# A change to a kernel

A Trainium2 kernel in Tile for eight cores. Each change is traced through the code before it is run; then its result is given, and at the end why.

## The reference

~~~python
import numpy as np
import jax
import jax.numpy as jnp
def _softmax(x, axis=-1):
    return jax.nn.softmax(x, axis=axis)
def _gelu(x):
    return jax.nn.gelu(x, approximate=True)
def _silu(x):
    return jax.nn.silu(x)
def _sigmoid(x):
    return jax.nn.sigmoid(x)
def _layernorm(x, axis=-1, eps=1e-05):
    m = jnp.mean(x, axis=axis, keepdims=True)
    v = jnp.var(x, axis=axis, keepdims=True)
    return (x - m) / jnp.sqrt(v + eps)
def _scatter_add(tgt, idx, src, axis=0):
    return tgt.at[idx].add(src)
def _segment_sum(src, seg, n):
    return jax.ops.segment_sum(src, seg, n)
kernel_name = 'mk_seq_preln_d1_jaxref_r8_823598'
def setup_float32(seed: int=0):
    np.random.seed(seed)
    _w = jnp.asarray
    def _L0_attn_setup():
        import jax, jax.numpy as jnp
        import numpy as np
        B, S, D = (2, 256, 128)
        N_HEADS, N_KV_HEADS = (16, 4)
        HEAD_DIM = D // N_HEADS
        KV_GROUPS = N_HEADS // N_KV_HEADS
        ROPE_BASE = 10000.0
        def _apply_rope(t, cos, sin):
            t1, t2 = jnp.split(t, 2, axis=-1)
            return jnp.concatenate([t1 * cos - t2 * sin, t1 * sin + t2 * cos], axis=-1)
        key = jax.random.key(0)
        ks = jax.random.split(key, 5)
        s = 0.02
        return {'x': jax.random.normal(ks[0], (B, S, D), dtype=jnp.float32), 'wq': jax.random.normal(ks[1], (D, D), dtype=jnp.float32) * s, 'wk': jax.random.normal(ks[2], (D, N_KV_HEADS * HEAD_DIM), dtype=jnp.float32) * s, 'wv': jax.random.normal(ks[3], (D, N_KV_HEADS * HEAD_DIM), dtype=jnp.float32) * s, 'wo': jax.random.normal(ks[4], (D, D), dtype=jnp.float32) * s}
    _L0_attn_in = _L0_attn_setup()
    def _L0_ffn_setup():
        import jax, jax.numpy as jnp
        import numpy as np
        B, S, H, E, K, I = (1, 64, 128, 16, 4, 128)
        ALPHA, LIMIT = (1.702, 7.0)
        key = jax.random.key(0)
        ks = jax.random.split(key, 7)
        return {'hidden_states': jax.random.normal(ks[0], (B, S, H), jnp.float32), 'router_w': jax.random.normal(ks[1], (H, E), jnp.float32) * 0.02, 'router_b': jax.random.normal(ks[2], (E,), jnp.float32) * 0.02, 'gate_up_proj': jax.random.normal(ks[3], (E, H, 2 * I), jnp.float32) * 0.02, 'gate_up_bias': jax.random.normal(ks[4], (E, 2 * I), jnp.float32) * 0.02, 'down_proj': jax.random.normal(ks[5], (E, I, H), jnp.float32) * 0.02, 'down_bias': jax.random.normal(ks[6], (E, H), jnp.float32) * 0.02}
    _L0_ffn_in = _L0_ffn_setup()
    _d = {'L0_attn_x': _L0_attn_in['x'], 'L0_attn_wq': _L0_attn_in['wq'], 'L0_attn_wk': _L0_attn_in['wk'], 'L0_attn_wv': _L0_attn_in['wv'], 'L0_attn_wo': _L0_attn_in['wo'], 'L0_ffn_router_w': _L0_ffn_in['router_w'], 'L0_ffn_router_b': _L0_ffn_in['router_b'], 'L0_ffn_gate_up_proj': _L0_ffn_in['gate_up_proj'], 'L0_ffn_gate_up_bias': _L0_ffn_in['gate_up_bias'], 'L0_ffn_down_proj': _L0_ffn_in['down_proj'], 'L0_ffn_down_bias': _L0_ffn_in['down_bias']}
    _x0 = _d['L0_attn_x']
    _d['L0_attn_x'] = jax.random.normal(jax.random.fold_in(jax.random.key(0), 1), (8, 512, 128), dtype=_x0.dtype)
    del _x0
    return _d
def reference_float32(L0_attn_x, L0_attn_wq, L0_attn_wk, L0_attn_wv, L0_attn_wo, L0_ffn_router_w, L0_ffn_router_b, L0_ffn_gate_up_proj, L0_ffn_gate_up_bias, L0_ffn_down_proj, L0_ffn_down_bias):
    def _L0_attn_ref(x, wq, wk, wv, wo):
        import jax, jax.numpy as jnp
        import numpy as np
        B, S, D = (2, 256, 128)
        N_HEADS, N_KV_HEADS = (16, 4)
        HEAD_DIM = D // N_HEADS
        KV_GROUPS = N_HEADS // N_KV_HEADS
        ROPE_BASE = 10000.0
        def _apply_rope(t, cos, sin):
            t1, t2 = jnp.split(t, 2, axis=-1)
            return jnp.concatenate([t1 * cos - t2 * sin, t1 * sin + t2 * cos], axis=-1)
        Bx, Sx, Dx = x.shape
        q = (x @ wq).reshape(Bx, Sx, N_HEADS, HEAD_DIM)
        k = (x @ wk).reshape(Bx, Sx, N_KV_HEADS, HEAD_DIM)
        v = (x @ wv).reshape(Bx, Sx, N_KV_HEADS, HEAD_DIM)
        half = HEAD_DIM // 2
        inv_freq = 1.0 / ROPE_BASE ** (jnp.arange(0, half, dtype=jnp.float32) / half)
        pos = jnp.arange(Sx, dtype=jnp.float32)
        ang = pos[:, None] * inv_freq[None, :]
        cos = jnp.cos(ang)[:, None, :]
        sin = jnp.sin(ang)[:, None, :]
        q = _apply_rope(q, cos, sin)
        k = _apply_rope(k, cos, sin)
        k = jnp.broadcast_to(k[:, :, None, :, :], (Bx, Sx, KV_GROUPS, N_KV_HEADS, HEAD_DIM)).reshape(Bx, Sx, N_HEADS, HEAD_DIM)
        v = jnp.broadcast_to(v[:, :, None, :, :], (Bx, Sx, KV_GROUPS, N_KV_HEADS, HEAD_DIM)).reshape(Bx, Sx, N_HEADS, HEAD_DIM)
        scale = 1.0 / jnp.sqrt(jnp.float32(HEAD_DIM))
        scores = jnp.einsum('bshd,bthd->bhst', q, k) * scale
        causal = jnp.tril(jnp.ones((Sx, Sx), dtype=bool))
        scores = jnp.where(causal[None, None, :, :], scores, jnp.float32(-jnp.inf))
        attn = jax.nn.softmax(scores, axis=-1)
        out = jnp.einsum('bhst,bthd->bshd', attn, v).reshape(Bx, Sx, Dx)
        return out @ wo
    def _L0_ffn_ref(hidden_states, router_w, router_b, gate_up_proj, gate_up_bias, down_proj, down_bias):
        import jax, jax.numpy as jnp
        import numpy as np
        B, S, H, E, K, I = (1, 64, 128, 16, 4, 128)
        ALPHA, LIMIT = (1.702, 7.0)
        b, s, h = hidden_states.shape
        x = hidden_states.reshape(-1, h)
        logits = x @ router_w + router_b
        topv, topi = jax.lax.top_k(logits, K)
        topw = jax.nn.softmax(topv, axis=-1)
        one_hot = (topi[..., None] == jnp.arange(E)).astype(topw.dtype)
        scores = jnp.einsum('tk,tke->te', topw, one_hot)
        gu = jnp.einsum('th,ehf->tef', x, gate_up_proj) + gate_up_bias
        gate = jnp.minimum(gu[..., ::2], LIMIT)
        up = jnp.clip(gu[..., 1::2], -LIMIT, LIMIT)
        glu = gate * jax.nn.sigmoid(gate * ALPHA)
        act = (up + 1.0) * glu
        expert_out = jnp.einsum('tei,eih->teh', act, down_proj) + down_bias
        out = jnp.einsum('te,teh->th', scores, expert_out)
        return out.reshape(b, s, h)
    x = L0_attn_x
    x = x + _L0_attn_ref(_layernorm(x, axis=-1), L0_attn_wq, L0_attn_wk, L0_attn_wv, L0_attn_wo)
    x = x + _L0_ffn_ref(_layernorm(x, axis=-1), L0_ffn_router_w, L0_ffn_router_b, L0_ffn_gate_up_proj, L0_ffn_gate_up_bias, L0_ffn_down_proj, L0_ffn_down_bias)
    return x
_drawn_inputs = setup_float32
def setup_float32(seed=0):
    import zlib
    import numpy as np
    out = dict(_drawn_inputs(seed))
    spreads = {}
    factors = {'L0_attn_wq': 8.0,
     'L0_attn_wk': 8.0,
     'L0_attn_wv': 8.0,
     'L0_attn_wo': 8.0,
     'L0_ffn_router_w': 3.801,
     'L0_ffn_router_b': 8.0,
     'L0_ffn_gate_up_proj': 4.154,
     'L0_ffn_gate_up_bias': 8.0,
     'L0_ffn_down_proj': 4.079,
     'L0_ffn_down_bias': 5.573}
    for name, (base, spread) in spreads.items():
        noise = np.random.default_rng([zlib.crc32(name.encode()), seed]).standard_normal(out[name].shape)
        drawn = base * np.exp(spread * noise) if base else spread * noise
        out[name] = jnp.asarray(drawn.astype(out[name].dtype))
    for name, factor in factors.items():
        out[name] = (out[name] * factor).astype(out[name].dtype)
    return out
def setup_inputs():
    return {k: jnp.asarray(v).astype(jnp.bfloat16) for k, v in setup_float32(0).items()}
def reference(**inputs):
    out = reference_float32(**{k: v.astype(jnp.float32) for k, v in inputs.items()})
    return jax.tree.map(lambda v: v.astype(jnp.bfloat16), out)
~~~

## The kernel

This version passes the check below. Lines that stand in the diff are not repeated here, as marked.

~~~python
# ... lines 1 to 13 stand in the diff
def input_shard_spec():
    return {"L0_attn_x": (("core_a", "core_b", "hbm"), None, None)}
def _rope_table():
# ... lines 17 to 169 stand in the diff
            nc.vector.tensor_tensor(an[:], O[:, :, 0:8], rc[:].unsqueeze(2).to_broadcast([128, 16, 8]), op=A.mult)
# ... lines 171 to 178 stand in the diff
            mv = rot.tile([128, 2], F32, name="mv")
            rs = rot.tile([128, 1], F32, name="rs")
            nc.vector.bn_stats(st[:], x1[:, qb])
            nc.vector.bn_aggr(mv[:], st[:])
            nc.gpsimd.tensor_scalar(out=rs[:], in0=mv[:, 1:2], scalar1=1e-5, scalar2=None, op0=A.add)
            nc.gpsimd.tensor_tensor(rs[:], rs[:], nhalf[:, 0:1], op=A.pow)
# ... lines 185 to 199 stand in the diff
            lg = rot.tile([128, n, 16], F32, name="lg")
            k1 = rot.tile([128, n, 16], I32, name="k1")
            key = rot.tile([128, n, 16], F32, name="key")
            nc.vector.tensor_copy(lg[:].rearrange("p n e -> p (n e)"), L)
            bits = lg[:].bitcast(I32)
            nc.vector.tensor_scalar(out=k1[:], in0=bits, scalar1=31, scalar2=15, op0=A.arith_shift_right,
                                    op1=A.bitwise_and)
# ... lines 207 to 213 stand in the diff
            z = rot.tile([128, n, 16], F32, name="z")
# ... lines 215 to 334 stand in the diff
~~~

## The check

Each version is built for the chip and then run in the instruction-level simulator with its race detector on. The run must end, and the outputs must be finite and agree with the reference within bounds. A version can fail by a data race, a semaphore race, a deadlock, NaN or inf, wrong values, a read of memory that it has not written, or a refusal by the build. The simulator fills memory that was never written with NaN and refuses most reads of bytes that still belong to an earlier tile. Tile gives a tile its slot at its first write; tiles of one tag take their slots in the order in which the code first writes them, while other ready work may be reordered; a deadlock over slots is found when the kernel is built. The race detector takes semaphore waits and drains, with what follows from them, as order. Queue order serves between TensorE's matmuls and transposes, except in the row-tile case below; on another engine it does not order a compute instruction's write after an earlier compute instruction's read, whatever the distance. It also counts as data races, when nothing orders them, two engines on one PSUM bank and 32-partition quadrant, reads included; two matmuls from different row tiles of one tiling mode into one bank and quadrant; and two Pool instructions in which different Q7 cores both read or both write the same 16 partitions, the cores being counted from each operand's start partition. A wait on an engine's compute instruction covers its earlier compute instructions. Most reads of SBUF or PSUM bytes last written under another tensor's name are refused, padding included.

## Change 1, to the kernel above

~~~diff
--- before.py
+++ after.py
@@ -1,13 +1,13 @@
 from concourse import mybir, bass
 from concourse.dve_ops import TENSOR_ADD_SAT
 import numpy as np
-import ml_dtypes
 A = mybir.AluOpType
 F = mybir.ActivationFunctionType
 BF = mybir.dt.bfloat16
 F32 = mybir.dt.float32
 I32 = mybir.dt.int32
 AX = mybir.AxisListType
+E = mybir.EngineType
 SCALE = float(1.0 / np.sqrt(np.float32(8.0)))
 ALPHA = 1.702
 SILU_MAX = float(7.0 * ALPHA / (1.0 + np.exp(-7.0 * ALPHA)))
@@ -17,153 +17,174 @@
     inv = 1.0 / 10000.0 ** (np.arange(4, dtype=np.float32) / np.float32(4))
     ang = np.arange(512, dtype=np.float32)[:, None] * inv[None, :]
     c, s = np.cos(ang), np.sin(ang)
-    t = np.concatenate([c, c, s, s], axis=1).astype(np.float32)
+    t = np.concatenate([c, c, -s, s], axis=1).astype(np.float32)
     return np.ascontiguousarray(t.reshape(4, 128, 16).transpose(1, 0, 2)).reshape(128, 64)
 def kernel(tc, ins, outs):
     nc = tc.nc
     x, out = ins["L0_attn_x"], outs[0]
-    rope_d = nc.inline_tensor(_rope_table(), name="rope_tab")
-    tie_d = nc.inline_tensor(np.tile(15 - np.arange(16, dtype=np.int32), (128, 4)), name="tie_tab")
+    tab = np.concatenate([_rope_table().view(np.int32), np.tile(15 - np.arange(16, dtype=np.int32), (128, 2))], axis=1)
+    tab_d = nc.inline_tensor(np.ascontiguousarray(tab), name="const_tab")
     with tc.sbuf_pool(name="sb", bufs=1) as sb, tc.sbuf_pool(name="rot", bufs=4) as rot, \
-            tc.psum_pool(name="ps", bufs=1) as ps:
+            tc.sbuf_pool(name="ptp", bufs=6) as ptp, tc.psum_pool(name="ps", bufs=1) as ps, \
+            tc.manual_schedule(engines={E.Activation}):
         x_sb = sb.tile([128, 4, 128], BF, name="x_sb")
         win = sb.tile([128, 192], BF, name="win")
-        wall = sb.tile([128, 352], BF, name="wall")
+        wall = sb.tile([128, 272], BF, name="wall")
         wo_sb = sb.tile([128, 128], BF, name="wo_sb")
         gu_sb = sb.tile([128, 16, 256], BF, name="gu_sb")
         wd_sb = sb.tile([128, 16, 128], BF, name="wd_sb")
-        gub = sb.tile([16, 256], BF, name="gub")
-        db = sb.tile([16, 128], BF, name="db")
+        gubp = sb.tile([128, 256], BF, name="gubp")
+        dbp = sb.tile([128, 128], BF, name="dbp")
         rw = sb.tile([128, 16], BF, name="rw")
         rb = sb.tile([1, 16], BF, name="rb")
-        cs = sb.tile([128, 4, 16], F32, name="cs")
-        tie = sb.tile([128, 4, 16], I32, name="tie")
+        ctab = sb.tile([128, 96], I32, name="ctab")
         ident = sb.tile([128, 128], BF, name="ident")
         cmat = sb.tile([128, 128], BF, name="cmat")
-        sel = sb.tile([16, 16, 128], BF, name="sel")
+        ind = sb.tile([128, 4, 128], BF, name="ind")
         ones = sb.tile([1, 128], BF, name="ones")
-        bg = sb.tile([128, 16], F32, name="bg")
         bu = sb.tile([128, 16], F32, name="bu")
         nhalf = sb.tile([128, 4], F32, name="nhalf")
+        warm = sb.tile([1, 1], F32, name="warm")
         xT = sb.tile([128, 512], BF, name="xT")
-        qk = sb.tile([128, 4, 5, 4, 32], BF, name="qk")
-        vaug = sb.tile([128, 4, 4, 9], BF, name="vaug")
-        qT = sb.tile([128, 5, 512], BF, name="qT")
+        qk = [sb.tile([128, 5, 4, 32], BF, name=f"qk{j}") for j in range(4)]
+        vaug = [sb.tile([128, 4, 9], BF, name=f"vaug{j}") for j in range(4)]
+        qT = [sb.tile([128, 5, 128], BF, name=f"qT{j}") for j in range(4)]
         st1 = sb.tile([128, 4, 6], F32, name="st1")
         mv1 = sb.tile([128, 4, 2], F32, name="mv1")
-        ve1 = sb.tile([128, 4], F32, name="ve1")
         rs1 = sb.tile([128, 4], F32, name="rs1")
         csr = sb.tile([128, 4, 16], F32, name="csr")
         x1 = sb.tile([128, 4, 128], F32, name="x1")
-        xn2T = sb.tile([128, 512], BF, name="xn2T")
-        wT = sb.tile([16, 512], BF, name="wT")
-        a_sb = sb.tile([128, 2, 8, 512], BF, name="a_sb")
-        o_sb = sb.tile([128, 4, 128], BF, name="o_sb")
-        ev = [sb.tile([128, 8, 256], BF, name=f"ev{i}") for i in range(2)]
+        xn2T = [sb.tile([128, 128], BF, name=f"xn2T{j}") for j in range(4)]
+        wpad = sb.tile([128, 4, 4, 32], BF, name="wpad")
+        wT = [sb.tile([128, 128], BF, name=f"wT{j}") for j in range(4)]
+        a_sb = sb.tile([128, 4, 4, 512], BF, name="a_sb")
+        s_sb = sb.tile([128, 4, 4, 512], BF, name="s_sb")
+        act = sb.tile([128, 4, 16, 128], BF, name="act")
+        o01 = sb.tile([128, 2, 128], BF, name="o01")
+        o2 = sb.tile([128, 128], BF, name="o2")
+        o3 = sb.tile([128, 128], BF, name="o3")
+        ev01 = sb.tile([128, 8, 256], BF, name="ev01")
+        ev2 = sb.tile([128, 8, 128], BF, name="ev2")
+        ev3 = sb.tile([128, 8, 128], BF, name="ev3")
         SC = [ps.tile([128, 2, 512], F32, name=f"SC{i}") for i in range(2)]
-        PV = [ps.tile([128, 512], F32, name=f"PV{i}") for i in range(2)]
+        PVB = ps.tile([128, 512], F32, name="PVB")
         M0 = ps.tile([128, 512], F32, name="M0")
-        M1 = ps.tile([128, 512], F32, name="M1")
+        U = [ps.tile([128, 512], F32, name=f"U{i}") for i in range(2)]
+        cs = ctab[:, 0:64].bitcast(F32).rearrange("p (a b) -> p a b", a=4)
+        tie = ctab[:, 64:96].rearrange("p (a b) -> p a b", a=2)
+        nc.vector.memset(nhalf[:], -0.5)
         nc.sync.dma_start(out=x_sb[:], in_=x[0].rearrange("(j p) d -> p j d", p=128))
         nc.scalar.dma_start(out=win[:, 0:128], in_=ins["L0_attn_wq"][:, :])
         nc.scalar.dma_start(out=win[:, 128:160], in_=ins["L0_attn_wk"][:, :])
-        nc.scalar.dma_start(out=win[:, 160:192], in_=ins["L0_attn_wv"][:, :])
-        nc.sync.dma_start(out=cs[:].rearrange("p a b -> p (a b)"), in_=rope_d[:, :])
+        nc.sync.dma_start(out=win[:, 160:192], in_=ins["L0_attn_wv"][:, :])
+        nc.sync.dma_start(out=ctab[:], in_=tab_d[:, :])
+        nc.scalar.activation(out=warm[:], in_=nhalf[0:1, 0:1], func=F.Exp)
         nc.sync.dma_start(out=wo_sb[:], in_=ins["L0_attn_wo"][:, :])
         nc.sync.dma_start(out=rw[:], in_=ins["L0_ffn_router_w"][:, :])
         nc.sync.dma_start(out=rb[:], in_=ins["L0_ffn_router_b"][:].unsqueeze(0))
-        nc.sync.dma_start(out=gub[:], in_=ins["L0_ffn_gate_up_bias"][:, :])
-        nc.sync.dma_start(out=db[:], in_=ins["L0_ffn_down_bias"][:, :])
-        nc.sync.dma_start(out=tie[:].rearrange("p a b -> p (a b)"), in_=tie_d[:, :])
+        for r in range(4):
+            nc.sync.dma_start(out=gubp[32 * r:32 * r + 4, :], in_=ins["L0_ffn_gate_up_bias"][4 * r:4 * r + 4, :])
         for i in range(2):
             nc.sync.dma_start(out=gu_sb[:, 8 * i:8 * i + 8, :],
                               in_=ins["L0_ffn_gate_up_proj"][8 * i:8 * i + 8].rearrange("e h f -> h e f"))
+        for r in range(4):
+            nc.sync.dma_start(out=dbp[32 * r:32 * r + 4, :], in_=ins["L0_ffn_down_bias"][4 * r:4 * r + 4, :])
         nc.sync.dma_start(out=wd_sb[:], in_=ins["L0_ffn_down_proj"].rearrange("e h f -> h e f"))
+        nc.vector.memset(cmat[:], -1.0 / 128)
         nc.gpsimd.memset(ident[:], 0.0)
         nc.gpsimd.affine_select(out=ident[:], in_=ident[:], pattern=[[1, 128]], base=0, channel_multiplier=-1,
                                 compare_op=A.not_equal, fill=1.0)
-        nc.vector.memset(cmat[:], -1.0 / 128)
         nc.gpsimd.affine_select(out=cmat[:], in_=cmat[:], pattern=[[1, 128]], base=0, channel_multiplier=-1,
                                 compare_op=A.not_equal, fill=127.0 / 128)
-        nc.vector.memset(nhalf[:], -0.5)
-        nc.vector.memset(qk[:], 0.0)
-        nc.vector.memset(qk[:, :, 4, :, 8:9], 1.0)
-        nc.vector.memset(vaug[:, :, :, 8:9], 1.0)
+        for j in range(4):
+            nc.vector.memset(qk[j][:], 0.0)
+            nc.vector.memset(qk[j][:, 4, :, 8:9], 1.0)
+            nc.vector.memset(vaug[j][:, :, 8:9], 1.0)
+        nc.vector.memset(gubp[:], 0.0)
+        nc.vector.memset(dbp[:], 0.0)
         nc.vector.memset(ones[:], 1.0)
-        nc.vector.memset(sel[:], 0.0)
         for j in range(4):
             nc.vector.bn_stats(st1[:, j], x_sb[:, j])
             nc.vector.bn_aggr(mv1[:, j], st1[:, j])
-        nc.vector.tensor_scalar(out=ve1[:], in0=mv1[:, :, 1], scalar1=1e-5, scalar2=None, op0=A.add)
-        nc.gpsimd.tensor_tensor(rs1[:], ve1[:], nhalf[:], op=A.pow)
-        nc.gpsimd.affine_select(out=sel[:], in_=sel[:], pattern=[[1, 16], [0, 128]], base=0, channel_multiplier=-1,
-                                compare_op=A.not_equal, fill=1.0)
+            if j == 0 or j == 3:
+                lo = 0 if j == 0 else 1
+                nc.gpsimd.tensor_scalar(out=rs1[:, lo:j + 1], in0=mv1[:, lo:j + 1, 1], scalar1=1e-5, scalar2=None,
+                                        op0=A.add)
+                nc.gpsimd.tensor_tensor(rs1[:, lo:j + 1], rs1[:, lo:j + 1], nhalf[:, lo:j + 1], op=A.pow)
+        xTp = U[0][:].bitcast(BF)
+        xTq = U[1][:].bitcast(BF)
+        nc.tensor.transpose(xTp[:, 0:128], x_sb[:, 0], ident[:])
         nc.tensor.matmul(M0[:, 0:192], lhsT=cmat[:], rhs=win[:], start=True, stop=True)
-        xTp = M1[:].bitcast(BF)
-        for j in range(4):
-            nc.tensor.transpose(xTp[:, 128 * j:128 * j + 128], x_sb[:, j], ident[:])
-        nc.scalar.activation(out=wall[:, 0:192], in_=M0[:, 0:192], func=F.Copy)
-        nc.scalar.activation(out=xT[:], in_=xTp[:, 0:512], func=F.Copy)
+        for j in range(1, 4):
+            nc.tensor.transpose(xTq[:, 128 * j:128 * j + 128], x_sb[:, j], ident[:])
         m0h = M0[:, 0:160].rearrange("p (h d) -> p h d", d=8)
-        wrh = wall[:, 192:352].rearrange("p (h d) -> p h d", d=8)
-        nc.vector.tensor_scalar(out=wrh[:, :, 0:4], in0=m0h[:, :, 4:8], scalar1=-1.0, scalar2=None, op0=A.mult)
-        nc.vector.tensor_copy(wrh[:, :, 4:8], m0h[:, :, 0:4])
-        nc.vector.tensor_tensor(csr[:], cs[:], rs1[:].unsqueeze(2).to_broadcast([128, 4, 16]), op=A.mult)
-        for j in range(4):
+        wrh = wall[:, 0:240].rearrange("p (h d) -> p h d", d=12)
+        nc.scalar.activation(out=xT[:, 0:128], in_=xTp[:, 0:128], func=F.Copy)
+        nc.scalar.activation(out=wrh[:, :, 4:12], in_=m0h, func=F.Copy)
+        nc.vector.tensor_copy(wrh[:, :, 0:4], m0h[:, :, 4:8])
+        nc.vector.tensor_copy(wall[:, 240:272], M0[:, 160:192])
+        nc.scalar.activation(out=xT[:, 128:512], in_=xTq[:, 128:512], func=F.Copy)
+        nc.vector.tensor_tensor(csr[:, 0], cs[:, 0], rs1[:, 0:1].to_broadcast([128, 16]), op=A.mult)
+        def qkv(j, T, evac):
             P = SC[j // 2][:, j % 2]
-            nc.tensor.matmul(P[:, 0:352], lhsT=xT[:, 128 * j:128 * j + 128], rhs=wall[:], start=True, stop=True)
+            nc.tensor.matmul(P[:, 0:272], lhsT=xT[:, 128 * j:128 * j + 128], rhs=wall[:], start=True, stop=True)
+            Ph = P[:, 0:240].rearrange("p (h d) -> p h d", d=12)
             t1 = rot.tile([128, 20, 8], F32, name="t1")
             t2 = rot.tile([128, 20, 8], F32, name="t2")
-            nc.vector.tensor_tensor(t1[:], P[:, 0:160].rearrange("p (h d) -> p h d", d=8),
+            nc.vector.tensor_tensor(t1[:], Ph[:, :, 4:12],
                                     csr[:, j, 0:8].unsqueeze(1).to_broadcast([128, 20, 8]), op=A.mult)
-            nc.vector.tensor_tensor(t2[:], P[:, 192:352].rearrange("p (h d) -> p h d", d=8),
+            nc.vector.tensor_tensor(t2[:], Ph[:, :, 0:8],
                                     csr[:, j, 8:16].unsqueeze(1).to_broadcast([128, 20, 8]), op=A.mult)
-            nc.vector.tensor_tensor(qk[:, j].rearrange("p c g d -> p (c g) d")[:, :, 0:8], t1[:], t2[:], op=A.add)
-            nc.vector.tensor_scalar(out=vaug[:, j, :, 0:8], in0=P[:, 160:192].rearrange("p (h d) -> p h d", d=8),
+            nc.vector.tensor_tensor(qk[j][:].rearrange("p c g d -> p (c g) d")[:, :, 0:8], t1[:], t2[:], op=A.add)
+            nc.vector.tensor_scalar(out=vaug[j][:, :, 0:8], in0=P[:, 240:272].rearrange("p (h d) -> p h d", d=8),
                                     scalar1=rs1[:, j:j + 1], scalar2=None, op0=A.mult)
-            T = (M0 if j % 2 == 0 else M1)[:].bitcast(BF)
             for c in range(5):
-                nc.tensor.transpose(T[:, 128 * c:128 * c + 128], qk[:, j, c].rearrange("p g d -> p (g d)"), ident[:])
+                nc.tensor.transpose(T[:, 128 * c:128 * c + 128], qk[j][:, c].rearrange("p g d -> p (g d)"), ident[:])
             src = T[:, 0:640].rearrange("p (c t) -> p c t", c=5)
-            nc.scalar.activation(out=qT[:, :, 128 * j:128 * j + 128], in_=src, func=F.Copy)
-        T = M0[:].bitcast(BF)
-        gub2 = gub[:].rearrange("e (i two) -> e two i", two=2)
-        nc.tensor.transpose(T[:, 0:16], gub2[:, 0, :], ident[0:16, 0:16])
-        nc.tensor.transpose(T[:, 16:32], gub2[:, 1, :], ident[0:16, 0:16])
-        nc.vector.tensor_scalar(out=bg[:], in0=T[:, 0:16], scalar1=ALPHA, scalar2=None, op0=A.mult)
-        nc.vector.tensor_scalar(out=bu[:], in0=T[:, 16:32], scalar1=1.0, scalar2=None, op0=A.add)
+            if evac == "a":
+                nc.scalar.activation(out=qT[j][:], in_=src, func=F.Copy)
+            else:
+                nc.vector.tensor_copy(qT[j][:], src)
         units = []
         for qb in range(4):
             for kb in [qb] + list(range(qb)):
                 for gp in range(2):
                     units.append((qb, kb, gp))
         PT = {}
-        def scores(u):
-            qb, kb, gp = units[u]
-            S = SC[u % 2]
+        nsc = [0]
+        def scores(qb, kb, gp):
+            S = SC[nsc[0] % 2]
+            nsc[0] += 1
             for gi in range(2):
                 g = 2 * gp + gi
-                nc.tensor.matmul(S[:, gi], lhsT=qT[32 * g:32 * g + 9, 4, 128 * kb:128 * kb + 128],
-                                 rhs=qT[32 * g:32 * g + 9, 0:4, 128 * qb:128 * qb + 128], start=True, stop=True)
-            p = rot.tile([128, 2, 4, 128], BF, name="PT")
-            PT[u] = p
+                nc.tensor.matmul(S[:, gi], lhsT=qT[kb][32 * g:32 * g + 9, 4, :],
+                                 rhs=qT[qb][32 * g:32 * g + 9, 0:4, :], start=True, stop=True)
+            p = ptp.tile([128, 2, 4, 128], BF, name="PT")
+            PT[(qb, kb, gp)] = p
             nc.scalar.activation(out=p[:].rearrange("p a c s -> p a (c s)"), in_=S[:], func=F.Exp, scale=SCALE)
             if kb == qb:
-                pv = p[:].rearrange("p a c s -> p (a c) s")
-                nc.gpsimd.affine_select(out=pv, in_=pv, pattern=[[0, 8], [1, 128]], base=0, channel_multiplier=-1,
+                pv_ = p[:].rearrange("p a c s -> p (a c) s")
+                nc.gpsimd.affine_select(out=pv_, in_=pv_, pattern=[[0, 8], [1, 128]], base=0, channel_multiplier=-1,
                                         compare_op=A.is_ge, fill=0.0)
-        def pv(u):
-            qb, kb, gp = units[u]
+        def pv(qb, kb, gp):
+            last_kb = (qb - 1) if qb > 0 else 0
             for gi in range(2):
                 g = 2 * gp + gi
                 for c in range(4):
                     h = 4 * c + g
-                    first = (kb == qb and gp == 0 and gi == 0 and c == 0)
-                    last_kb = (qb - 1) if qb > 0 else 0
-                    nc.tensor.matmul(PV[qb % 2][:, 9 * h:9 * h + 9], lhsT=PT[u][:, gi, c], rhs=vaug[:, kb, g],
-                                     start=first, stop=(kb == last_kb), skip_group_check=True)
-        def post(qb):
-            O = PV[qb % 2][:, 0:144].rearrange("p (h d) -> p h d", d=9)
+                    nc.tensor.matmul(PVB[:, 9 * h:9 * h + 9], lhsT=PT[(qb, kb, gp)][:, gi, c], rhs=vaug[kb][:, g],
+                                     start=(kb == qb and gp == 0 and gi == 0 and c == 0), stop=(kb == last_kb),
+                                     skip_group_check=True)
+        def attend(qb):
+            us = [un for un in units if un[0] == qb]
+            for i in range(len(us) + 2):
+                if i < len(us):
+                    scores(*us[i])
+                if i >= 2:
+                    pv(*us[i - 2])
+        def post(qb, late=False):
+            cp = (lambda o, i: nc.scalar.activation(out=o, in_=i, func=F.Copy)) if late else nc.vector.tensor_copy
+            O = PVB[:, 0:144].rearrange("p (h d) -> p h d", d=9)
             rc = rot.tile([128, 16], F32, name="rc")
             nc.vector.reciprocal(rc[:], O[:, :, 8])
             an = rot.tile([128, 16, 8], BF, name="an")
@@ -171,8 +192,7 @@
             T = M0[:].bitcast(BF)
             nc.tensor.transpose(T[:, 0:128], an[:].rearrange("p h d -> p (h d)"), ident[:])
             oT = rot.tile([128, 128], BF, name="oT")
-            nc.vector.tensor_copy(oT[:], T[:, 0:128])
-            yield
+            cp(oT[:], T[:, 0:128])
             nc.tensor.matmul(M0[:, 0:128], lhsT=oT[:], rhs=wo_sb[:], start=True, stop=True)
             nc.vector.tensor_tensor(x1[:, qb], M0[:, 0:128], x_sb[:, qb], op=A.add)
             st = rot.tile([128, 6], F32, name="st")
@@ -185,15 +205,13 @@
             xn = rot.tile([128, 128], BF, name="xn")
             nc.vector.tensor_scalar(out=xn[:], in0=x1[:, qb], scalar1=mv[:, 0:1], scalar2=rs[:, 0:1],
                                     op0=A.subtract, op1=A.mult)
-            yield
             nc.tensor.transpose(T[:, 0:128], xn[:], ident[:])
-            nc.vector.tensor_copy(xn2T[:, 128 * qb:128 * qb + 128], T[:, 0:128])
-            yield
-        def router(G):
+            cp(xn2T[qb][:], T[:, 0:128])
+        def router(G, late=False):
             n = len(G)
             L = M0[:, 0:16 * n]
             for i, qb in enumerate(G):
-                nc.tensor.matmul(L[:, 16 * i:16 * i + 16], lhsT=xn2T[:, 128 * qb:128 * qb + 128], rhs=rw[:],
+                nc.tensor.matmul(L[:, 16 * i:16 * i + 16], lhsT=xn2T[qb][:], rhs=rw[:],
                                  start=(i == 0), stop=False, skip_group_check=True)
                 nc.tensor.matmul(L[:, 16 * i:16 * i + 16], lhsT=ones[:], rhs=rb[:],
                                  start=False, stop=True, skip_group_check=True)
@@ -207,7 +225,6 @@
             nc.vector.tensor_tensor(k1[:], k1[:], tie[:, 0:n], op=A.bitwise_xor)
             nc.vector.scalar_tensor_tensor(out=key[:].bitcast(I32), in0=bits, scalar=-16, in1=k1[:],
                                            op0=A.bitwise_and, op1=A.bitwise_or)
-            yield
             m8 = rot.tile([128, n, 8], F32, name="m8")
             for i in range(n):
                 nc.vector.max(m8[:, i], key[:, i])
@@ -215,120 +232,126 @@
             t = rot.tile([128, n, 16], F32, name="t")
             nc.vector.tensor_tensor(z[:], key[:], m8[:, :, 0:1].to_broadcast([128, n, 16]), op=A.subtract)
             nc.scalar.activation(out=t[:], in_=z[:], func=F.Tanh, scale=0.5)
-            yield
             d = rot.tile([128, n, 16], F32, name="d")
             nc.vector.tensor_scalar(out=d[:], in0=t[:], scalar1=-1.0, scalar2=1.0, op0=A.mult, op1=A.add)
             nc.vector.reciprocal(d[:], d[:])
             nc.vector.scalar_tensor_tensor(out=d[:], in0=t[:], scalar=1.0, in1=d[:], op0=A.add, op1=A.mult)
+            s = rot.tile([128, n], F32, name="s")
             for i in range(n):
                 nc.vector.scalar_tensor_tensor(out=d[:, i], in0=key[:, i], scalar=m8[:, i, 3:4], in1=d[:, i],
                                                op0=A.is_ge, op1=A.mult)
-            s = rot.tile([128, n], F32, name="s")
             nc.vector.tensor_reduce(out=s[:], in_=d[:], axis=AX.X, op=A.add)
             nc.vector.reciprocal(s[:], s[:])
-            w = rot.tile([128, n, 16], BF, name="w")
-            nc.vector.tensor_tensor(w[:], d[:], s[:].unsqueeze(2).to_broadcast([128, n, 16]), op=A.mult)
-            yield
             T = M0[:].bitcast(BF)
             for i, qb in enumerate(G):
-                nc.tensor.transpose(T[0:16, 128 * i:128 * i + 128], w[:, i], ident[:])
-            nc.vector.tensor_copy(wT[:, 128 * G[0]:128 * G[0] + 128 * n], T[0:16, 0:128 * n])
-            yield
+                nc.vector.tensor_scalar(out=wpad[:, qb, :, 0:4], in0=d[:, i].rearrange("p (r k) -> p r k", k=4),
+                                        scalar1=s[:, i:i + 1], scalar2=None, op0=A.mult)
+            for i, qb in enumerate(G):
+                nc.tensor.transpose(T[:, 128 * i:128 * i + 128], wpad[:, qb].rearrange("p r k -> p (r k)"), ident[:])
+                if late:
+                    nc.scalar.activation(out=wT[qb][:], in_=T[:, 128 * i:128 * i + 128], func=F.Copy)
+                else:
+                    nc.vector.tensor_copy(wT[qb][:], T[:, 128 * i:128 * i + 128])
         gu2 = gu_sb[:].rearrange("p e (i two) -> p e two i", two=2)
-        def up(G, gi, p, bank):
-            T = 128 * len(G)
-            t0 = 128 * G[0]
-            for k in range(2):
-                nc.tensor.matmul(bank[:, k * T:(k + 1) * T], lhsT=gu2[:, 2 * p + k, 1, :], rhs=xn2T[:, t0:t0 + T],
+        nU = [0]
+        def ubank():
+            nU[0] += 1
+            return U[nU[0] % 2]
+        def up(qb, q):
+            B = ubank()
+            for k in range(4):
+                nc.tensor.matmul(B[:, 128 * k:128 * k + 128], lhsT=gu2[:, 4 * q + k, 1, :], rhs=xn2T[qb][:],
                                  start=(k == 0), stop=True, skip_group_check=True)
-            nc.vector.custom_op(TENSOR_ADD_SAT, out=a_sb[:, gi, p].rearrange("p (k t) -> p k t", k=2),
-                                in0=bank.rearrange("p (k t) -> p k t", k=2),
-                                in1=bu[:, 2 * p:2 * p + 2].unsqueeze(2).to_broadcast([128, 2, T]), s0=8.0, s1=-6.0)
-        def gate(G, gi, p, bank):
-            T = 128 * len(G)
-            t0 = 128 * G[0]
-            s = rot.tile([128, 2, T], BF, name="s_g")
-            for k in range(2):
-                nc.tensor.matmul(bank[:, k * T:(k + 1) * T], lhsT=gu2[:, 2 * p + k, 0, :], rhs=xn2T[:, t0:t0 + T],
-                                 start=(k == 0), stop=True, skip_group_check=True)
-            for k in range(2):
-                nc.scalar.activation(out=s[:, k], in_=bank[:, k * T:(k + 1) * T], func=F.Silu, scale=ALPHA,
-                                     bias=bg[:, 2 * p + k:2 * p + k + 1])
-            return s
-        def comb(G, gi, p, bank, s, dn):
-            T = 128 * len(G)
-            t0 = 128 * G[0]
-            for k in range(2):
-                nc.tensor.matmul(bank[:, k * T:(k + 1) * T], lhsT=sel[:, 2 * p + k, :], rhs=wT[:, t0:t0 + T],
-                                 start=(k == 0), stop=True, skip_group_check=True)
-            s2 = rot.tile([128, 2 * T], BF, name="s2")
-            nc.vector.scalar_tensor_tensor(out=s2[:], in0=s[:].rearrange("p k t -> p (k t)"), scalar=SILU_MAX,
-                                           in1=bank, op0=A.min, op1=A.mult)
-            act = rot.tile([128, 2, T], BF, name="act")
-            nc.vector.tensor_tensor(act[:].rearrange("p k t -> p (k t)"), s2[:], a_sb[:, gi, p], op=A.mult)
-            for k in range(2):
-                for i in range(len(G)):
-                    nc.tensor.matmul(dn[:, 128 * i:128 * i + 128], lhsT=act[:, k, 128 * i:128 * i + 128],
-                                     rhs=wd_sb[:, 2 * p + k, :], start=False, stop=(p == 7 and k == 1),
-                                     skip_group_check=True)
-        def moe(G, gi, banks_g, banks_w, dn, ups=None):
-            n = len(G)
-            for i, qb in enumerate(G):
-                nc.tensor.matmul(dn[:, 128 * i:128 * i + 128], lhsT=wT[:, 128 * qb:128 * qb + 128], rhs=db[:],
-                                 start=(i == 0), stop=False, skip_group_check=True)
-            for p in range(8):
-                if ups is not None:
-                    up(G, gi, p, ups)
-                s = gate(G, gi, p, banks_g[p % 2])
-                comb(G, gi, p, banks_w[p % 2], s, dn)
-                yield
-            nc.vector.scalar_tensor_tensor(out=o_sb[:, G[0]:G[0] + n].rearrange("p j d -> p (j d)"), in0=dn[:, 0:128 * n],
-                                           scalar=1.0 / ALPHA,
-                                           in1=x1[:, G[0]:G[0] + n].rearrange("p j d -> p (j d)"),
-                                           op0=A.mult, op1=A.add)
-        nc.vector.tensor_scalar(out=db[:], in0=db[:], scalar1=ALPHA, scalar2=None, op0=A.mult)
-        G0, G1 = [0, 1], [2, 3]
-        def chain_up():
-            for p in range(8):
-                up(G0, 0, p, M1[:])
-                yield
-        NU = len(units)
-        LAG = 2
-        queue = []
-        def pull(n):
-            while queue and n > 0:
-                try:
-                    next(queue[0])
-                    n -= 1
-                except StopIteration:
-                    queue.pop(0)
-        for u in range(NU + LAG):
-            if u < NU:
-                scores(u)
-            if u >= LAG:
-                v = u - LAG
-                pv(v)
-                qb = units[v][0]
-                if v + 1 == NU or units[v + 1][0] != qb:
-                    queue.append(post(qb))
-                    if qb == G0[-1]:
-                        queue.append(router(G0))
-                        queue.append(chain_up())
-                    if qb == G1[-1]:
-                        queue.append(router(G1))
-                pull(2)
-        pull(1000)
-        for _ in moe(G0, 0, [SC[0][:, 0], SC[0][:, 1]], [SC[1][:, 0], SC[1][:, 1]], PV[0][:]):
-            pass
-        for _ in moe(G1, 1, [SC[0][:, 0], SC[0][:, 1]], [SC[1][:, 0], SC[1][:, 1]], PV[1][:], ups=M1[:]):
-            pass
-        with tc.collective(replica_groups=[list(range(8))], shared_outs=[e[:] for e in ev], sems=2) as cc:
-            for i in range(2):
-                cc.remote_dma_broadcast_einops(ev[i][:], o_sb[:, 2 * i:2 * i + 2, :].rearrange("p j d -> p (j d)"),
-                                               remote_sem=cc.sems[i], repeat="R p f -> S p R f")
-            for i in range(2):
-                cc.wait_inc(cc.sems[i], 16, acquire=[ev[i][:]])
+            nc.vector.custom_op(TENSOR_ADD_SAT, out=a_sb[:, qb, q].rearrange("p (k t) -> p k t", k=4),
+                                in0=B[:].rearrange("p (k t) -> p k t", k=4),
+                                in1=bu[:, 4 * q:4 * q + 4].unsqueeze(2).to_broadcast([128, 4, 128]), s0=8.0, s1=-6.0)
+        gub2 = gubp[:].rearrange("e (i two) -> e two i", two=2)
+        def gates(qb):
+            for q in range(4):
+                nc.tensor.matmul(SC[q // 2][:, q % 2], lhsT=gub2[32 * q:32 * q + 4, 0, :],
+                                 rhs=ind[32 * q:32 * q + 4].rearrange("p e t -> p (e t)"),
+                                 start=True, stop=False, skip_group_check=True)
+            for q in range(4):
+                for k in range(4):
+                    nc.tensor.matmul(SC[q // 2][:, q % 2, 128 * k:128 * k + 128], lhsT=gu2[:, 4 * q + k, 0, :],
+                                     rhs=xn2T[qb][:], start=False, stop=True, skip_group_check=True)
+                if q % 2 == 1:
+                    nc.scalar.activation(out=s_sb[:, qb, q - 1:q + 1], in_=SC[q // 2][:], func=F.Silu, scale=ALPHA)
+        def comb(qb, q, pool_b):
+            B = ubank()
+            for k in range(4):
+                nc.tensor.matmul(B[:, 128 * k:128 * k + 128], lhsT=ind[32 * q:32 * q + 4, k, :],
+                                 rhs=wT[qb][32 * q:32 * q + 4, :], start=(k == 0), stop=True, skip_group_check=True)
+            s2 = rot.tile([128, 512], BF, name="s2")
+            nc.vector.scalar_tensor_tensor(out=s2[:], in0=s_sb[:, qb, q], scalar=SILU_MAX, in1=B[:],
+                                           op0=A.min, op1=A.mult)
+            (nc.gpsimd if pool_b else nc.vector).tensor_tensor(
+                act[:, qb, 4 * q:4 * q + 4].rearrange("p k t -> p (k t)"), s2[:], a_sb[:, qb, q], op=A.mult)
+        def down(qb, dn, o):
+            nc.tensor.matmul(dn, lhsT=wT[qb][:], rhs=dbp[:], start=True, stop=False, skip_group_check=True)
+            for e in range(16):
+                nc.tensor.matmul(dn, lhsT=act[:, qb, e], rhs=wd_sb[:, e, :], start=False, stop=(e == 15),
+                                 skip_group_check=True)
+            nc.vector.scalar_tensor_tensor(out=o, in0=dn, scalar=1.0 / ALPHA, in1=x1[:, qb], op0=A.mult, op1=A.add)
+        with tc.collective(replica_groups=[list(range(8))], shared_outs=[ev01[:], ev2[:], ev3[:]], sems=3) as cc:
+            Mb, U0b, U1b = M0[:].bitcast(BF), U[0][:].bitcast(BF), U[1][:].bitcast(BF)
+            qkv(0, Mb, "a")
+            nc.vector.tensor_tensor(csr[:, 1:4], cs[:, 1:4], rs1[:, 1:4].unsqueeze(2).to_broadcast([128, 3, 16]),
+                                    op=A.mult)
+            attend(0)
+            qkv(1, U0b, "v")
+            qkv(2, U1b, "v")
+            qkv(3, U0b, "v")
+            post(0)
+            attend(1)
+            nc.gpsimd.memset(ind[:], 0.0)
+            for r in range(4):
+                nc.gpsimd.affine_select(out=ind[:], in_=ind[:], pattern=[[-1, 4], [0, 128]], base=-32 * r,
+                                        channel_multiplier=1, compare_op=A.not_equal, fill=1.0)
+            nc.gpsimd.memset(wpad[:], 0.0)
+            nc.gpsimd.tensor_scalar(out=dbp[:], in0=dbp[:], scalar1=ALPHA, scalar2=None, op0=A.mult)
+            nc.tensor.transpose(U1b[:, 0:128], gub2[:, 1, :], ident[:])
+            nc.vector.tensor_scalar(out=bu[:].rearrange("p (r k) -> p r k", k=4),
+                                    in0=U1b[:, 0:128].rearrange("p (r k) -> p r k", k=32)[:, :, 0:4],
+                                    scalar1=1.0, scalar2=None, op0=A.add)
+            post(1)
+            attend(2)
+            router([0, 1])
+            for qb in (0, 1):
+                for q in range(4):
+                    up(qb, q)
+            gates(0)
+            gates(1)
+            post(2)
+            attend(3)
+            for qb in (0, 1):
+                for q in range(4):
+                    comb(qb, q, q % 2 == 1)
+                down(qb, M0[:, 0:128], o01[:, qb])
+            cc.remote_dma_broadcast_einops(ev01[:], o01[:].rearrange("p j d -> p (j d)"), remote_sem=cc.sems[0],
+                                           repeat="R p f -> S p R f")
+            router([2])
+            for q in range(4):
+                up(2, q)
+            gates(2)
+            post(3, late=True)
+            router([3], late=True)
+            for q in range(4):
+                comb(2, q, q % 2 == 1)
+            down(2, M0[:, 0:128], o2[:])
+            cc.remote_dma_broadcast_einops(ev2[:], o2[:], remote_sem=cc.sems[1], repeat="R p f -> S p R f")
+            gates(3)
+            for q in range(4):
+                up(3, q)
+            for q in range(4):
+                comb(3, q, False)
+            down(3, M0[:, 0:128], o3[:])
+            cc.remote_dma_broadcast_einops(ev3[:], o3[:], remote_sem=cc.sems[2], repeat="R p f -> S p R f")
+            cc.wait_inc(cc.sems[0], 16, acquire=[ev01[:]])
+            cc.wait_inc(cc.sems[1], 16, acquire=[ev2[:]])
+            cc.wait_inc(cc.sems[2], 16, acquire=[ev3[:]])
         o = out.rearrange("r (j p) d -> j p r d", p=128)
-        for i in range(2):
-            for jj in range(2):
-                (nc.sync if jj == 0 else nc.scalar).dma_start(out=o[2 * i + jj], in_=ev[i][:, :, 128 * jj:128 * jj + 128])
+        for jj in range(2):
+            nc.sync.dma_start(out=o[jj], in_=ev01[:, :, 128 * jj:128 * jj + 128])
+        nc.sync.dma_start(out=o[2], in_=ev2[:])
+        nc.sync.dma_start(out=o[3], in_=ev3[:])
~~~

### Trace

1. Hunks in the diff's order.
- Header: `E` is added and `ml_dtypes` dropped. The rope table becomes `[c, c, -s, s]`. The two constant tables merge into `ctab` [128, 96] I32. `ptp` has bufs=6, and `manual_schedule` covers Activation.
- Tiles: `wall` narrows to 272 columns. `qk`, `vaug`, `qT`, `xn2T`, `wT` become per-block lists. `gubp`, `dbp`, `ind`, `wpad`, `s_sb`, `act` are new. PSUM becomes `SC` x2, `PVB`, `M0`, `U` x2.
- Loads: bias rows go to partitions 32r..32r+3 of `gubp` and `dbp`. Memsets of both appear further down.
- Projection: `wrh` has 12 columns per head, and the `qkv` helper takes a transpose bank.
- Attention: `scores` and `pv` are keyed by (qb, kb, gp), `attend` by qb. `post` and `router` lose their yields.
- Experts: `up`, `gates`, `comb`, `down` work per block. The gate bias is a matmul.
- Collective: three broadcasts, sems 0 to 2, then four stores.

2. Does PSUM fit? Each `SC` tile is 2x512 fp32, two banks, so 4 in all; `PVB`, `M0` and two `U` add 4. That is 8 of 8 banks. In SBUF the largest tiles are 16 KiB per partition each (`a_sb`, `s_sb`, `act`), far under the limit. Closed.

3. Does the new rope layout hold? `wrh[:, :, 4:12]` takes all eight columns of a head and `wrh[:, :, 0:4]` takes `m0h[:, :, 4:8]`. `Ph[:, :, 0:8]` is therefore [t2, t1], and the multiplier `csr[:, j, 8:16]` is [-s, s]. The sum is [t1 c - t2 s, t2 c + t1 s], as the reference has it. Twenty heads x 12 = 240, then V at 240:272. `csr[:, 0]` is written before `qkv(0)`, and `csr[:, 1:4]` before `qkv(1)`. Both use `rs1` columns from the two Pool passes, 0:1 at j=0 and 1:4 at j=3. The layout agrees.

4. Attention for qb=0: units (0,0,0) and (0,0,1). `attend` runs scores at i=0,1 and pv at i=2,3, with two PT tiles live. For qb=3 there are 8 units with a lag of 2, so at most three are live against six slots. `start` is set only at (kb == qb, gp=0, gi=0, c=0), the first matmul into `PVB`. Later columns find clear `has_written` bits and overwrite, as the Trainium skill states on its PSUM page. `post(qb)` reads `PVB` before the next `attend` writes it, in code order, so the reuse is tracked. Head 4c+g uses kv head g, which matches the broadcast. Closed.

5. Do two row tiles meet in one bank? In `gates`, the K=4 matmul of q writes bank `SC[q // 2][:, q % 2]`; q=0,1,2,3 take four different banks. The K=128 matmuls that follow use the full array, so they are not another row tile of the same mode. In `comb`, q and q+2 share a `U` bank with different row tiles, but the DVE read of q lies between them. In `scores`, g=0 and g=2 share a bank across units with the Exp read between. No two row tiles meet unordered.

6. Gate values: `SC` gets gate bias plus gate projection, then Silu with scale ALPHA, equal to the old bias `bg`. `ind[32q+k, k, :]` is 1, from `base=-32 * r`, `channel_multiplier=1`, pattern [-1, 4]: p - 32r - e = 0. So the bias matmul selects row 32q+k of `gubp`. The up bias comes from the transpose of `gub2[:, 1, :]`, columns 32r+k, plus 1.0. The indexing is right, provided `gubp` holds the biases.

7. Who wrote `gubp` last before those reads? First, in code order, comes `nc.sync.dma_start(out=gubp[32 * r:32 * r + 4, :], ...)` for r=0..3. After the loads of `gu_sb`, `dbp`, `wd_sb`, the masks, and the `qk` loop comes `nc.vector.memset(gubp[:], 0.0)`. The memset covers all 128 partitions, including rows 0..3, 32..35, 64..67, 96..99. Dependencies follow the traced order, so this write-after-write makes the memset wait for the DMAs and land last. That prevents a race but fixes the order the wrong way: `gubp` is all zero.

8. Is there a later reload? The only later mentions of `gubp` are reads through `gub2`. None writes it. So the gate bias matmul adds 0, and `bu` becomes 1.0 in every column.

9. The same for `dbp`: the four DMAs into `dbp[32 * r:32 * r + 4, :]` precede `nc.vector.memset(dbp[:], 0.0)`. The Pool multiply by ALPHA then scales zeros. In `down`, `lhsT=wT[qb][:], rhs=dbp[:]` adds 0, so the down bias is lost also.

10. How large is this? The gate/up bias has deviation 0.02 x 8 = 0.16, and the down bias 0.02 x 5.573 = 0.11. A softmax-weighted mean over four experts leaves a down bias of about 0.06 per output element, on a residual of order 1. Missing gate and up biases add further error in every token. These are systematic errors well above bf16 rounding; the exact bounds are not printed. Everything stays finite: zeros are written values.

11. Remaining places: could slots deadlock? Activation runs in code order, and each ACT input is produced by work earlier in the code. `rot` tiles have four slots and their readers come in the same block; `s_sb`, `act`, `a_sb` are not rotated. No cycle shows.

12. Are the Pool operands legal? `act` is formed from `s2` and `a_sb`, all SBUF; `rs1`, `mv1`, `dbp` likewise. They start at partition 0, so each core keeps its own 16 partitions. `wpad` is zeroed by Pool before `router` writes its columns 0:4, so the whole-tile transpose reads written bytes. Router's `tie[:, 0:n]` needs n at most 2, and the groups are [0, 1], [2], [3].

13. Collective: each sem takes one broadcast and one wait for 16, with `ev01`, `ev2`, `ev3` acquired before the stores. The shapes are 8x256 and 8x128 per partition, and the stores map to o[0..3]. No shared count appears.

14. Weighing: the memsets over `gubp` and `dbp` are certain on every schedule, since the tracked order puts them after the loads. No race, space or deadlock fault was found ahead of them. The forecast is a run that ends with finite outputs lacking all expert biases, so values outside the bounds. The residual doubt is the width of those bounds and the unseen builder helpers.

Verdict before the run: it gives wrong values (chance of passing: 5 in 100).

### Result

The version gave wrong values.

~~~text
AssertionError: relative error 5.385240e-02 > 2e-2
assert 0.053852404177847674 < 0.02
~~~

## Trying a fix

Steps 7 to 9 found this fault. The relative error 5.385240e-02 against 2e-2 fits step 10's missing biases of `gubp` and `dbp`. Both zero fills must precede the row loads; moving them up keeps the padding rows written, which narrower memsets after the loads would complicate.

~~~diff
--- before.py
+++ after.py
@@ -74,4 +74,6 @@
         tie = ctab[:, 64:96].rearrange("p (a b) -> p a b", a=2)
         nc.vector.memset(nhalf[:], -0.5)
+        nc.vector.memset(gubp[:], 0.0)
+        nc.vector.memset(dbp[:], 0.0)
         nc.sync.dma_start(out=x_sb[:], in_=x[0].rearrange("(j p) d -> p j d", p=128))
         nc.scalar.dma_start(out=win[:, 0:128], in_=ins["L0_attn_wq"][:, :])
@@ -101,6 +103,4 @@
             nc.vector.memset(qk[j][:, 4, :, 8:9], 1.0)
             nc.vector.memset(vaug[j][:, :, 8:9], 1.0)
-        nc.vector.memset(gubp[:], 0.0)
-        nc.vector.memset(dbp[:], 0.0)
         nc.vector.memset(ones[:], 1.0)
         for j in range(4):
~~~

The eight row loads now wait for the zero fills and land last, so rows 32r to 32r+3 hold the biases and the other rows hold zeros. Every reader comes later in the code. No tile or semaphore count changes. The risk left is a second value fault hidden below the first, in the rope layout, the indicator rows or the clamps; the recount of these finds none, so a pass is likely. Chance of passing: 90 in 100.

The patched version passed the check.

The run confirms that the two fills ahead of the row loads bring the values within bounds; the patched version was not run on a chip. It cures the fault: the padding stays zero and the biases survive. All of the change is kept; given up is the freedom of the row loads to start before the fills. The fills could also stand directly before each loop of row loads.

## Why change 1 failed

Tile keeps two writes of the same bytes in the order in which the code makes them, so the later memset wins over a load. This comes from Tile's dependency tracking. A chip would be harmed as well, since the same semaphores enforce the same order and the biases are erased there too. In the kernel before the change `gub` and `db` were loaded whole, with no padding and no memset.

The trace in hindsight. The forecast was right, by the right cause. Steps 7 to 9 decided it, and the patched version bears them out.

Step 5 is false in "In `scores`, g=0 and g=2 share a bank across units". The units alternate gp=0 and gp=1, and so does `SC[nsc[0] % 2]`, with an even number of units in each `attend`. So gp=0 always writes `SC[0]` and gp=1 always writes `SC[1]`, and with `S[:, gi]` each g keeps a bank of its own. The conclusion of step 5 stands, and what it says of `gates` and `comb` is true.

Step 10's deviations recount: 0.02 x 8 = 0.16 and 0.02 x 5.573 = 0.11. Its 0.06 is an estimate, and no run separates the share of each lost bias. The doubt about the width of the bounds is settled: the limit is 2e-2. Step 11 on slots was borne out: the run reached the comparison of values, so the build found no deadlock. The pass of the patched version shows that no second fault was hidden below the first in this check.

To carry over. When a change pads a tile and loads only some rows by DMA, check that the memset of the whole tile stands before the loads in the code, because Tile's write-after-write order otherwise keeps the zeros.
